# A change to a kernel

A Trainium2 kernel in raw Bass. Each change is traced through the code before it is run; then its result is given, and at the end why.

## The inputs

From the reference program:

~~~python
kernel_name = 'mk_flamingo_gated_d4_seqx_r8_16d327'
~~~

The reference program's inputs, by name, type and shape:

~~~text
x: float32 [4, 512, 128]
ctx_1024: float32 [4, 77, 128]
mask_SxS2_bk0: bool [512, 77]
mask_BxS2_ik0: int32 [4, 77]
mask_BxS2_if1: int32 [4, 77]
g_xattn: float32 [4]
g_ffn: float32 [4]
L0_xattn_Wq: float32 [128, 128]
L0_xattn_bq: float32 [128]
L0_xattn_Wk: float32 [128, 128]
L0_xattn_bk: float32 [128]
L0_xattn_Wv: float32 [128, 128]
L0_xattn_bv: float32 [128]
L0_xattn_Wo: float32 [128, 128]
L0_xattn_bo: float32 [128]
L0_ffn_Win: float32 [128, 64]
L0_ffn_bin_: float32 [64]
L0_ffn_W1: float32 [64, 16]
L0_ffn_b1: float32 [64, 16]
L0_ffn_W2: float32 [64, 16]
L0_ffn_b2: float32 [64]
L0_ffn_Wout: float32 [64, 128]
L0_ffn_bout: float32 [128]
L1_xattn_Wq: float32 [128, 128]
L1_xattn_bq: float32 [128]
L1_xattn_Wk: float32 [128, 128]
L1_xattn_bk: float32 [128]
L1_xattn_Wv: float32 [128, 128]
L1_xattn_bv: float32 [128]
L1_xattn_Wo: float32 [128, 128]
L1_xattn_bo: float32 [128]
L1_xattn_w1: float32 [64, 3]
L1_xattn_b1: float32 [64]
L1_xattn_w2: float32 [64, 64]
L1_xattn_b2: float32 [64]
L1_xattn_w3: float32 [1, 64]
L1_xattn_b3: float32 [1]
L1_ffn_router_w: float32 [128, 4]
L1_ffn_router_b: float32 [4]
L1_ffn_w1: float32 [4, 128, 512]
L1_ffn_w3: float32 [4, 128, 512]
L1_ffn_w2: float32 [4, 512, 128]
L2_xattn_Wq: float32 [128, 128]
L2_xattn_bq: float32 [128]
L2_xattn_Wk: float32 [128, 128]
L2_xattn_bk: float32 [128]
L2_xattn_Wv: float32 [128, 128]
L2_xattn_bv: float32 [128]
L2_xattn_Wo: float32 [128, 128]
L2_xattn_bo: float32 [128]
L2_ffn_gate_w: float32 [8, 128]
L2_ffn_rms_w: float32 [128]
L2_ffn_W1: float32 [8, 352, 128]
L2_ffn_W2: float32 [8, 352, 128]
L2_ffn_W3: float32 [8, 128, 352]
L3_xattn_W: float32 [128, 128]
L3_xattn_diagonal: float32 [128]
L3_ffn_W_experts: float32 [8, 128, 128]
L3_ffn_b_experts: float32 [8, 128]
L3_ffn_W_router: float32 [8, 128]
L3_ffn_b_router: float32 [8]
~~~

## The kernel

This version passes the check below. Parts that the changes do not touch are left out, as marked.

~~~python
import math
from contextlib import ExitStack
import concourse.bass as bass
from concourse import mybir
F32 = mybir.dt.float32
F32R = mybir.dt.float32r
BF16 = mybir.dt.bfloat16
ALU = mybir.AluOpType
ACT = mybir.ActivationFunctionType
AX = mybir.AxisListType
P = 128
T = 4
N = P * T
B = 4
STREAMS = 2
S2 = 77
H = 16
HD = 8
G = 4
J = H // G
ROOT = float(HD) ** -0.5
OFF = float(2.0 ** 100)
PAD = -3.0e38
# ... lines 24 to 33 left out
EMAX = 8
QK = 96
LG = 16
# ... lines 37 to 46 left out
    def up(self, *key, by=1):
        self.total += by
        self.counts[key] = self.total
        return (self.sem, by)
    def at(self, *key):
        return (self.sem, self.seen[key] if self.seen else 1)
def build(nc, a, out, seen, counts):
    with ExitStack() as ctx:
        sems = []
        def sb(name, shape, dt=F32):
            return ctx.enter_context(nc.sbuf_tensor(name, shape, dt))
# ... lines 58 to 61 left out
        bank = [ctx.enter_context(nc.psum_tensor(f"bank{i}", [P, 512], F32)) for i in range(8)]
        ident = sb("ident", [P, P])
# ... lines 64 to 68 left out
        ones = sb("ones", [P, P])
# ... lines 70 to 78 left out
        bcol = sb("bcol", [P, 3, 2, G])
# ... lines 80 to 96 left out
        m1_w2 = sb("m1_w2", [P, MOE1, F1 // P, P])
        m2_router = sb("m2_router", [P, MOE2])
        m2_rms = sb("m2_rms", [P, 1])
        m2_w1 = sb("m2_w1", [P, MOE2 * F2])
        m2_w2 = sb("m2_w2", [P, MOE2 * F2])
        m2_w3 = sb("m2_w3", [P, MOE2, 3, P])
        m3_router = sb("m3_router", [P, MOE3])
        m3_rb = sb("m3_rb", [1, MOE3])
        m3_w = sb("m3_w", [P, MOE3, P])
# ... lines 106 to 111 stand in the diff
            nat1 = [tmp(f"nat1{i}", [P, P]) for i in range(3)]
            Wq = [tmp(f"Wq{l}", [P, P]) for l in range(3)]
            Wk = [tmp(f"Wk{l}", [P, P]) for l in range(3)]
            nat_in = tmp("nat_in", [P, M0])
            natwo = tmp("natwo", [P, P])
            brow = tmp("brow", [1, 2, 3, P])
            nat3x = tmp("nat3x", [P, P])
            nat_t1 = tmp("nat_t1", [64, 3])
            nat_t2 = tmp("nat_t2", [64, 64])
# ... lines 121 to 135 left out
            zeroed = sig("zeroed")
# ... lines 137 to 230 left out
            def _(pool):
                pool.memset(ident[:], 0.0)
                pool.memset(ones[:], 1.0)
                pool.memset(quad[:], 1.0)
                pool.memset(minus_half[:], -0.5)
                pool.memset(onesb[:], 1.0).then_inc(*zeroed.up("all"))
                pool.wait_ge(*zeroed.at("all"))
                pool.affine_select(out=ident[:], in_=ident[:], compare_op=ALU.not_equal, fill=1.0, base=0,
                                   pattern=[[-1, P]], channel_multiplier=1).then_inc(*const.up("ident"))
                pool.affine_select(out=quad_b[:], in_=quad[:], compare_op=ALU.is_ge, fill=0.0, base=0,
                                   pattern=[[-32, 4], [-HD, J]], channel_multiplier=1).then_inc(*const.up("quad_low"))
# ... lines 242 to 247 stand in the diff
                dve.wait_ge(*landed["mask"].at("all"))
                dve.tensor_copy(mf[:], m8[:]).then_inc(*folded.up("mask8"))
                dve.wait_ge(*folded.at("mask8"))
                dve.tensor_scalar(mf[:], mf[:], -1.0, OFF, ALU.add, ALU.mult).then_inc(*folded.up("mask"))
                dve.wait_ge(*folded.at("mask"))
                dve.tensor_copy(mask_q[:], mf[:])
                dve.wait_ge(*landed["turn"].at("all"))
                dve.tensor_tensor(nat_f0[:, 3, :].rearrange("c (m i) -> c m i", i=I0),
                                  nat_f0[:, 0, :].rearrange("c (m i) -> c m i", i=I0),
                                  nat_bin[:].unsqueeze(2).to_broadcast([C0, M0 // C0, I0]), ALU.mult) \
                    .then_inc(*folded.up("binw"))
                dve.wait_ge(*folded.at("binw"))
                dve.tensor_tensor(nat_f0[:, 3, :], nat_f0[:, 3, :], nat_f0[:, 1, :], ALU.add).then_inc(*folded.up("b1"))
                dve.wait_ge(*const.at("ident"))
                dve.tensor_copy(identb[:], ident[:])
                for pick, e in ((pick1, MOE1), (pick2, MOE2)):
                    dve.tensor_tensor(pick[:], ident[0:2 * e, 0:e], ident[0:2 * e, e:2 * e], ALU.add)
                dve.wait_ge(*const.at("quad"))
                dve.tensor_reduce(hmask[:], quad[:].rearrange("p q j -> p j q"), AX.X, ALU.add)
# ... lines 267 to 275 left out
                for l in range(3):
                    for wide, w in ((WqR, Wq), (WkR, Wk)):
                        dve.tensor_copy(wide[l][:].rearrange("p g (q c) -> p g q c", c=32),
                                        w[l][:].rearrange("p (g c) -> p g c", c=32).unsqueeze(2).to_broadcast([P, G, 4, 32]))
                dve.tensor_copy(f0_in[:].rearrange("p (m i) -> p m i", i=I0), nat_in[:].unsqueeze(2).to_broadcast([P, M0, I0]))
                for c in range(C0):
                    dve.tensor_scalar(f0_out[:, c, :], f0_out[:, c, :], f0_cols[:, 2, c:c + 1], None, ALU.mult)
                dve.wait_ge(*turned.at("columns"))
                dve.tensor_copy(bcol[:], bank[0][:, 0:24].rearrange("p (l i g) -> p l i g", l=3, i=2))
                dve.tensor_tensor(f0_bias[:], bank[0][:, 24:25], f0_bout[:], ALU.add)
                for f, s in enumerate((ROOT / (N * S2), -ROOT / N, 1.0 / (N * (S2 - 1)))):
                    dve.tensor_scalar(t_w1b[:, f, :], bank[1][:, f * 64:(f + 1) * 64], s, None, ALU.mult)
            @block.tensor
            def _(pe):
                pe.wait_ge(*const.at("ident"))
                for i, (load, row) in enumerate(groups):
# ... lines 292 to 298 left out
                    for src, dst, at in row:
                        k, m = src.shape
                        op = pe.transpose(bank[i % 8][0:m, at:at + k], src, ident[0:k, 0:k])
                    op.then_inc(*turned.up(i))
                last = len(groups) - 1
                for i in range(max(0, last - 7), last + 1):
                    pe.wait_ge(*(keptA if i % 2 else keptD).at(i))
                pe.wait_ge(*landed["small"].at("all"))
                for l in range(3):
                    for i in range(2):
                        for g in range(G):
                            c = (l * 2 + i) * G + g
                            for q in range(4):
                                pe.matmul(bank[0][32 * q:32 * q + 32, c:c + 1], brow[0:1, i, l, 32 * g:32 * g + 32],
                                          ones[0:1, 0:1], start=True, stop=True, tile_position=(0, 32 * q))
                pe.matmul(bank[0][:, 24:25], f0_wout[:], f0_b2[:], start=True, stop=True)
                for f in range(3):
                    op = pe.matmul(bank[1][:, f * 64:(f + 1) * 64], ident[0:3, f:f + 1].to_broadcast([3, P]), t_w1T[:], start=True, stop=True)
                op.then_inc(*turned.up("columns"))
        main(nc, a, out, dict(locals()))
def main(nc, a, out, v):
    ctx, sb, sig, bank = v["ctx"], v["sb"], v["sig"], v["bank"]
    ident, identb = v["ident"], v["identb"]
    quad, hmask, ones, onesb, minus_half, gates_col = (v[n] for n in (
        "quad", "hmask", "ones", "onesb", "minus_half", "gates_col"))
    WqR, WkR, Wv, Wo, rows, bcol, W3x, diag = (v[n] for n in ("WqR", "WkR", "Wv", "Wo", "rows", "bcol", "W3x", "diag"))
    t_w1b, t_b1, t_b2, t_w2T, t_w3, t_b3 = (v[n] for n in ("t_w1b", "t_b1", "t_b2", "t_w2T", "t_w3", "t_b3"))
    f0_in, f0_out, f0_cols, f0_bias = (v[n] for n in ("f0_in", "f0_out", "f0_cols", "f0_bias"))
# ... lines 327 to 332 stand in the diff
    def two(name, shape, dt=F32):
        return [sb(f"{name}{s}", shape, dt) for s in range(STREAMS)]
    x = two("x", [P, T, P])
    ctxn = two("ctxn", [S2, P])
    ctxT = two("ctxT", [P, S2])
    xf = two("xf", [P, N])
# ... lines 339 to 347 stand in the diff
    mr_i = two("mr_i", [1, 2, S2], mybir.dt.int32)
    mk = two("mk", [S2, 4])
# ... lines 350 to 356 stand in the diff
    gp = two("gp", [P, T, 2 * EMAX])
    gs = two("gs", [P, 2, T])
    gT = two("gT", [2 * EMAX, N], F32R)
    x2r = two("x2r", [P, 2, S2])
    nm3 = two("nm3", [P, T])
    nmT3 = two("nmT3", [1, N])
    xn = sb("xn", [P, T, P])
    Ksp = sb("Ksp", [P, G, S2])
    qsum = sb("qsum", [P, G])
# ... lines 366 to 368 left out
    x1r = [Os[:, s, :] for s in range(STREAMS)]
    rden = sb("rden", [P, G, T, J])
    att = sb("att", [P, T, P])
    attT = sb("attT", [P, N])
    oT = sb("oT", [P, N])
    hb = [sb(f"hb{i}", [P, N]) for i in range(3)]
    xw = [sb(f"xw{i}", [P, N]) for i in range(2)]
    Eb = sb("Eb", [P, 2, J * S2])
    Eq = sb("Eq", [P, 2, J * S2])
# ... lines 378 to 393 stand in the diff
    to_clear = range(mine[0], mine[1] + 1)
    xv = a["x"].rearrange("(i s) (p t) d -> i s p t d", s=STREAMS, t=T)
    ov = out.rearrange("(i s) (p t) d -> i s p t d", s=STREAMS, t=T)
    cv = a["ctx_1024"].rearrange("(i s) k d -> i s k d", s=STREAMS)
    ik = a["mask_BxS2_ik0"].rearrange("(i s) k -> i s k", s=STREAMS)
    jf = a["mask_BxS2_if1"].rearrange("(i s) k -> i s k", s=STREAMS)
    MHA = ("A0", "A1", "A2")
    NS = T * G
    chunks = {"F1": [(e, i, o, m) for e in range(MOE1) for i, (o, m) in enumerate(pieces(F1))],
              "F2": [(e, i, o, m) for e in range(MOE2) for i, (o, m) in enumerate(pieces(F2))]}
    Q0 = 5
    S0 = Q0 + G
    S1 = S0 + NS
    RING = (1, 0, 4)
    def steps_pre(k):
        if k in MHA:
            return S1 + (13 if k == "A1" else 3)
        return 5 if k == "F0" else 11
    def steps_main(k):
        return {"A": H + 4, "F": 0}[k[0]] if k in MHA else {"A3": 3, "F0": C0 + 4, "F3": MOE3 + 3}.get(k) or len(chunks[k]) + 3
# ... lines 414 to 427 left out
    it = ctx.enter_context(nc.Fori(0, B // STREAMS))
    with nc.Block() as block:
        @block.sync
        def _(sp):
            for s in range(STREAMS):
# ... lines 433 to 437 left out
            for s in range(STREAMS):
                sp.wait_ge(*done_x.at(UNITS - STREAMS + s))
                sp.dma_start(ov[it, s], x[s][:]).then_inc(*stored.up(s, by=16))
            sp.wait_ge(*stored.at(STREAMS - 1))
        @block.gpsimd
        def _(pool):
            def pre(u):
                s, k = u % STREAMS, kind(u)
                pool.wait_ge(*mv_s.at(u))
                pool.tensor_scalar_add(rstd[s][:, 0, :], mv[s][:, :, 1], LN_EPS).then_inc(*rs_s.up(u, "eps"))
                pool.wait_ge(*rs_s.at(u, "eps"))
                pool.tensor_tensor(rstd[s][:, 1, :], rstd[s][:, 0, :], minus_half[:], ALU.pow).then_inc(*rs_s.up(u))
                if k == "F2":
                    pool.wait_ge(*rs_s.at(u))
                    pool.tensor_tensor(rstd[s][:, 2, :], rstd[s][:, 1, :], rstd[s][:, 1, :], ALU.mult).then_inc(*rs_s.up(u, "sq"))
                    pool.wait_ge(*rs_s.at(u, "sq"))
                    pool.tensor_tensor(rstd[s][:, 2, :], rstd[s][:, 2, :], mv[s][:, :, 1], ALU.mult).then_inc(*rs_s.up(u, "ms"))
                    pool.wait_ge(*rs_s.at(u, "ms"))
                    pool.tensor_scalar_add(rstd[s][:, 2, :], rstd[s][:, 2, :], RMS_EPS).then_inc(*rs_s.up(u, "ms_eps"))
                    pool.wait_ge(*rs_s.at(u, "ms_eps"))
                    pool.tensor_tensor(rstd[s][:, 3, :], rstd[s][:, 2, :], minus_half[:], ALU.pow).then_inc(*rs_s.up(u, "rms"))
                for i in range(steps_pre(k)):
                    if k == "A1" and S0 + 3 <= i < S1 + 3:
                        n = i - S0 - 3
                        pool.wait_ge(*eexp.at(u, n))
                        if n >= 2:
                            pool.wait_ge(*temp.at(u, "sums", n - 2))
                        pool.tensor_tensor(Eq[:, n % 2, :], Eb[:, n % 2, :], Eb[:, n % 2, :], ALU.mult).then_inc(*esq.up(u, n))
                    yield
# ... lines 467 to 483 stand in the diff
            def pre(u):
                s, k = u % STREAMS, kind(u)
                l = int(k[1])
                def normalized():
                    act.wait_ge(*xT_ps.at(u, T - 1))
                    act.activation(xf[s][:], bank[4][:], ACT.Copy, scale=m2_rms[:, 0:1] if k == "F2" else 1.0) \
                        .then_inc(*xf_s.up(u))
                for i in range(steps_pre(k)):
                    if k in MHA:
                        if i == 1 and k == "A0":
                            act.wait_ge(*ctx_ps.at(s))
                            act.activation(ctxT[s][:], bank[1][:, 0:S2], ACT.Copy).then_inc(*ctx_t.up(s))
                        if i == 3:
                            if u >= 1 and kind(u - 1) == k:
                                act.wait_ge(*kt_s.at(u - 1, J - 1))
# ... lines 499 to 507 stand in the diff
                        if i == 4:
                            normalized()
                        if Q0 < i <= Q0 + G:
# ... lines 511 to 524 stand in the diff
                                                    accum_out=Z[:, 0, t, g * J + j:g * J + j + 1])
                            op.then_inc(*eexp.up(u, n))
                        if i == S1 + 2:
                            act.wait_ge(*nmps.at(u))
                            for g in range(G):
                                act.activation(Qs[s][QK:QK + H, g, :], bank[4][QK:QK + H, :], ACT.Copy).then_inc(*nmT_s.up(u, g))
                        if i == S1 + 6:
                            act.wait_ge(*tps.at(u, 0))
                            act.activation(hid[:, 0, :], bank[0][0:64, 0:H], ACT.Gelu, bias=t_b1[:, 0:1]).then_inc(*tact.up(u, 0))
                        if i == S1 + 8:
                            act.wait_ge(*tps.at(u, 1))
                            act.activation(hid[:, 1, :], bank[1][0:64, 0:H], ACT.Gelu, bias=t_b2[:, 0:1]).then_inc(*tact.up(u, 1))
                        if i == S1 + 11:
                            act.wait_ge(*temp.at(u, "clip"))
                            act.activation(invt[:, 1, :], invt[:, 0, :], ACT.Exp, scale=-1.0).then_inc(*tact.up(u, 2))
# ... lines 540 to 544 left out
                    elif k == "A3":
                        if i == 6:
                            act.wait_ge(*qps.at(u, 0))
                            act.activation(x1r[s], bank[0][:], ACT.Relu).then_inc(*qhi.up(u, 0))
# ... lines 549 to 551 left out
                    elif k in router:
                        E = router[k][2]
                        if i == 7:
                            act.wait_ge(*less.at(u))
                            act.activation(gw[s][:, :, 0:E], gw[s][:, :, 0:E], ACT.Exp).then_inc(*ge.up(u))
                        if i == 10:
                            act.wait_ge(*gps.at(u))
                            act.activation(gT[s][0:2 * E, :], bank[4][0:2 * E, :], ACT.Copy).then_inc(*gT_s.up(u))
                    yield
            def body(u):
                s, k = u % STREAMS, kind(u)
                l = int(k[1])
                if k in MHA:
# ... lines 565 to 569 left out
                    for h in range(H):
# ... lines 571 to 573 left out
                        if l == 1:
                            act.wait_ge(*temp.at(u, "invt"))
                        act.activation(PT[h % NPT][:], bank[(2, 3, 5)[h % 3]][0:S2, :], ACT.Exp,
                                       scale=invt[:, 2, h:h + 1] if l == 1 else ROOT,
                                       bias=mk[s][:, 2:3] if l == 2 else 0.0).then_inc(*pt.up(u, h))
# ... lines 579 to 589 left out
                if k == "A3":
                    act.wait_ge(*st.at(u, 0))
                    act.activation(PT[0][:], bank[2][0:S2, :], ACT.Exp, bias=mk[s][:, 3:4]).then_inc(*pt.up(u, 0))
# ... lines 593 to 596 left out
                if k == "F0":
                    for c in range(C0):
# ... lines 599 to 601 left out
                        act.activation(hb[c % 3][:], bank[(2, 3, 6)[c % 3]][:], ACT.Relu, scale=f0_cols[:, 0, c:c + 1],
                                       bias=f0_cols[:, 1, c:c + 1]).then_inc(*chkA.up(u, c))
# ... lines 604 to 616 left out
                act.activation(oT[:], bank[5][:], ACT.Identity, bias=f0_bias[:, 0:1] if k == "F0" else 0.0) \
# ... lines 618 to 623 left out
        def _(dve):
            def pre(u):
                s, k = u % STREAMS, kind(u)
                l = int(k[1])
                def statistics():
                    if u < STREAMS:
                        dve.wait_ge(*in_x[s].at("all"))
                    else:
                        dve.wait_ge(*done_x.at(u - STREAMS))
                    for t in range(T):
                        dve.bn_stats(stats[s][:, t, :], x[s][:, t, :]).then_inc(*stat_s.up(u, t))
                    for t in range(T):
                        dve.wait_ge(*stat_s.at(u, t))
                        op = dve.bn_aggr(mv[s][:, t, :], stats[s][:, t, :])
                    op.then_inc(*mv_s.up(u))
                def masks():
                    dve.wait_ge(*in_mask[s].at(1, 1))
                    dve.tensor_copy(mk[s][:, 0:1], mk_i[s][:, 0:1])
                    dve.tensor_copy(mk[s][:, 3:4], mk_i[s][:, 1:2])
                    dve.tensor_copy(mr_f[s][:], mr_i[s][:]).then_inc(*msk.up("raw", s))
                    dve.wait_ge(*msk.at("raw", s))
                    dve.tensor_scalar(mk[s][:, 1:2], mk[s][:, 0:1], 0.0, None, ALU.not_equal)
                    dve.tensor_scalar(mk[s][:, 3:4], mk[s][:, 3:4], -1.0, 1.0e4, ALU.add, ALU.mult)
                    dve.tensor_scalar(mr_f[s][:, 0, :], mr_f[s][:, 0, :], 0.0, None, ALU.not_equal).then_inc(*msk.up("kept", s))
                    dve.wait_ge(*msk.at("kept", s))
# ... lines 649 to 655 stand in the diff
                    dve.wait_ge(*rs_s.at(u))
                    if u >= 1:
                        dve.wait_ge(*xT_ps.at(u - 1, T - 1))
                    for t in range(T):
                        dve.tensor_scalar(xn[:, t, :], x[s][:, t, :], mv[s][:, t, 0:1], rstd[s][:, 1, t:t + 1],
                                          ALU.subtract, ALU.mult).then_inc(*xn_s.up(u, t))
                    if k == "F2":
                        for t in range(T):
                            dve.wait_ge(*xn_s.at(u, t))
                            dve.scalar_tensor_tensor(out=x[s][:, t, :], in0=xn[:, t, :], scalar=gates_col[:, 1, 2:3],
                                                     in1=x[s][:, t, :], op0=ALU.mult, op1=ALU.add).then_inc(*xn_s.up(u, t, "x"))
                        dve.wait_ge(*rs_s.at(u, "rms"))
                        for t in range(T):
                            dve.wait_ge(*xn_s.at(u, t, "x"))
                            dve.tensor_scalar(xn[:, t, :], xn[:, t, :], rstd[s][:, 3, t:t + 1], None, ALU.mult) \
# ... lines 671 to 677 stand in the diff
                    for t in range(T):
                        dve.max(top[s][:, t, :], lg[s][:, t, :]).then_inc(*lg_s.up(u, "top", t))
                    dve.wait_ge(*lg_s.at(u, "top", T - 1))
                    dve.tensor_tensor(gw[s][:, :, 0:E], lg[s][:, :, 0:E], top[s][:, :, 0:1].to_broadcast([P, T, E]),
                                      ALU.subtract).then_inc(*less.up(u))
                    dve.memset(top[s][:, :, 2:8], PAD).then_inc(*lg_s.up(u, "two"))
                    dve.wait_ge(*lg_s.at(u, "two"))
                    for t in range(T):
                        dve.match_replace(rep[s][:, t, :], in_to_replace=top[s][:, t, :], in_values=lg[s][:, t, :],
                                          imm_value=-PAD).then_inc(*lg_s.up(u, "rep", t))
                    dve.wait_ge(*lg_s.at(u, "rep", T - 1))
                    dve.tensor_tensor(rep[s][:, :, 0:E], rep[s][:, :, 0:E], lg[s][:, :, 0:E], ALU.not_equal) \
                        .then_inc(*lg_s.up(u, "sel"))
                def weigh_experts(E):
                    dve.wait_ge(*ge.at(u))
                    dve.wait_ge(*lg_s.at(u, "sel"))
                    if k == "F3":
                        dve.tensor_reduce(gs[s][:, 0, :], gw[s][:, :, 0:E], AX.X, ALU.add).then_inc(*lg_s.up(u, "sum"))
                        dve.wait_ge(*lg_s.at(u, "sum"))
                    dve.tensor_tensor(gw[s][:, :, 0:E], gw[s][:, :, 0:E], rep[s][:, :, 0:E], ALU.mult) \
                        .then_inc(*lg_s.up(u, "kept"))
                    dve.wait_ge(*lg_s.at(u, "kept"))
                    if k != "F3":
                        dve.tensor_reduce(gs[s][:, 0, :], gw[s][:, :, 0:E], AX.X, ALU.add).then_inc(*lg_s.up(u, "sum"))
# ... lines 702 to 704 left out
                    dve.tensor_tensor(gw[s][:, :, 0:E], gw[s][:, :, 0:E],
                                      gs[s][:, 1, :].unsqueeze(2).to_broadcast([P, T, E]), ALU.mult) \
                        .then_inc(*lg_s.up(u, "whole"))
                    dve.wait_ge(*lg_s.at(u, "whole"))
                    dve.tensor_copy(gp[s][:, :, 0:E].bitcast(F32R), gw[s][:, :, 0:E]).then_inc(*lg_s.up(u, "high"))
                    dve.wait_ge(*lg_s.at(u, "high"))
                    dve.tensor_tensor(gp[s][:, :, E:2 * E], gw[s][:, :, 0:E], gp[s][:, :, 0:E], ALU.subtract) \
                        .then_inc(*lg_s.up(u, "gates"))
                for i in range(steps_pre(k)):
# ... lines 714 to 719 left out
                    if k in MHA:
                        if i == 4:
                            dve.wait_ge(*ksp.at(u, G - 1))
                            for g in range(G):
                                dve.scalar_tensor_tensor(out=Ksp[32:64, g, :], in0=bank[0][32:64, g * S2:(g + 1) * S2],
                                                         scalar=bcol[32:64, l, 1, g:g + 1], in1=Ksp[32:64, g, :],
                                                         op0=ALU.add, op1=ALU.subtract).then_inc(*klo.up(u, g))
                        if i == 5:
                            dve.wait_ge(*klo.at(u, G - 1))
                            ktv = KT[s][0:QK].rearrange("p (g j) k -> p g j k", j=J)
                            for j in range(J):
                                dve.tensor_scalar(ktv[:, :, j, :], Ksp[0:QK], hmask[0:QK, j:j + 1], None, ALU.mult) \
                                    .then_inc(*kt_s.up(u, j))
                        if Q0 + 2 <= i < Q0 + 2 + G:
                            g = i - Q0 - 2
                            dve.wait_ge(*qhi.at(u, g))
                            dve.scalar_tensor_tensor(out=Qs[s][64:QK, g, :], in0=bank[RING[g % 3]][64:QK, :],
                                                     scalar=bcol[64:QK, l, 0, g:g + 1], in1=Qs[s][64:QK, g, :].bitcast(F32),
                                                     op0=ALU.add, op1=ALU.subtract).then_inc(*qlo.up(u, g))
                        if S0 < i <= S1:
                            n = i - S0 - 1
                            t, g = n // G, n % G
                            dve.wait_ge(*sps.at(u, n))
# ... lines 743 to 758 stand in the diff
                            dve.tensor_reduce(feat[:, 1, :], nm[s][:].rearrange("p t h -> p h t"), AX.X, ALU.add)
                            dve.tensor_tensor(pk[0:QK], qsum[0:QK], ksum[s][0:QK], ALU.mult).then_inc(*temp.up(u, "pk"))
                            dve.wait_ge(*temp.at(u, "inv"))
                            dve.tensor_tensor(zt[:, 1], Z[:, 1], zt[:, 0], ALU.mult).then_inc(*temp.up(u, "z1"))
                            dve.wait_ge(*temp.at(u, "z1"))
                            dve.tensor_tensor(zt[:, 1], zt[:, 1], zt[:, 0], ALU.mult).then_inc(*temp.up(u, "z2"))
                            dve.wait_ge(*temp.at(u, "z2"))
                            dve.tensor_scalar(zt[:, 1], zt[:, 1], 1.0 / S2, None, ALU.subtract).then_inc(*temp.up(u, "z3"))
                            dve.tensor_tensor(feat[:, 0, :].rearrange("p (g j) -> p g j", j=J),
                                              pk[:].unsqueeze(2).to_broadcast([P, G, J]),
                                              quad[:, 0:1, :].to_broadcast([P, G, J]), ALU.mult)
                            dve.wait_ge(*temp.at(u, "z3"))
                            dve.tensor_reduce(feat[:, 2, :], zt[:, 1].rearrange("p t h -> p h t"), AX.X, ALU.add) \
                                .then_inc(*temp.up(u, "feat"))
                        if i == S1 + 10:
                            dve.wait_ge(*tps.at(u, 2))
                            dve.tensor_scalar(invt[:, 0, :], bank[0][0:S2, 0:H], t_b3[:, 0:1], LOG_T_MIN, ALU.add, ALU.max) \
                                .then_inc(*temp.up(u, "low"))
                            dve.wait_ge(*temp.at(u, "low"))
                            dve.tensor_scalar(invt[:, 0, :], invt[:, 0, :], LOG_T_MAX, None, ALU.min).then_inc(*temp.up(u, "clip"))
                        if i == S1 + 12:
                            dve.wait_ge(*tact.at(u, 2))
                            if u >= 1 and kind(u - 1) == k:
                                dve.wait_ge(*pt.at(u - 1, H - 1))
                            dve.tensor_scalar(invt[:, 2, :], invt[:, 1, :], 0.5, None, ALU.mult).then_inc(*temp.up(u, "invt"))
                    elif k == "A3":
                        if i == 5:
                            dve.wait_ge(*x2_s.at(u))
                            dve.tensor_scalar(x2r[s][:, 1, :], x2r[s][:, 0, :], diag[:, 0:1], None, ALU.mult).then_inc(*qlo.up(u, 1))
                        if i == 8:
                            dve.wait_ge(*sps.at(u, 0))
                            dve.tensor_reduce(nm3[s][:], bank[1][:, 0:T * S2].rearrange("p (t k) -> p t k", k=S2), AX.X, ALU.max,
                                              negate=True).then_inc(*nm_s.up(u, 0))
                    elif k in router:
                        E = router[k][2]
                        if i == 6:
                            two_largest(E)
                        if i == 8:
                            weigh_experts(E)
                    yield
            def body(u):
                s, k = u % STREAMS, kind(u)
                l = int(k[1])
                gate = gates_col[:, 0 if k[0] == "A" else 1, l:l + 1]
                def residual(src, after):
                    dve.wait_ge(*after.at(u))
                    dve.scalar_tensor_tensor(out=x[s][:].rearrange("p t d -> p (t d)"), in0=src[:], scalar=gate,
                                             in1=x[s][:].rearrange("p t d -> p (t d)"), op0=ALU.mult, op1=ALU.add) \
                        .then_inc(*done_x.up(u))
                if k in MHA:
                    def divide(g):
# ... lines 810 to 813 left out
                        dve.reciprocal(rden[:, g], turned[:, :, :, HD]).then_inc(*norm.up(u, g, "inv"))
                        dve.wait_ge(*norm.at(u, g, "inv"))
                        dve.tensor_tensor(att[:, :, 32 * g:32 * g + 32].rearrange("p t (j d) -> p t j d", d=HD),
                                          turned[:, :, :, 0:HD], rden[:, g].unsqueeze(3).to_broadcast([P, T, J, HD]),
                                          ALU.mult).then_inc(*norm.up(u, g))
# ... lines 819 to 829 left out
                if k == "A3":
# ... lines 831 to 834 left out
                    dve.tensor_scalar(gs[s][:, 1, :], gs[s][:, 0, :], gate, None, ALU.mult).then_inc(*x3_s.up(u, "gate"))
# ... lines 836 to 841 left out
                    op.then_inc(*done_x.up(u))
# ... lines 843 to 847 left out
                if k in chunks:
                    def share(e):
                        dve.wait_ge(*wbps.at(u, e))
                        dve.tensor_tensor(xw[e % 2][:], xf[s][:], bank[7][:], ALU.mult).then_inc(*xw_s.up(u, e))
                    share(0)
                    for n, (e, i, o, m) in enumerate(chunks[k]):
                        dve.wait_ge(*chkA.at(u, n))
                        dve.wait_ge(*chk.at(u, n))
                        dve.tensor_tensor(hb[n % 3][0:m, :], hb[n % 3][0:m, :], bank[(2, 3, 6)[(2 * n + 1) % 3]][0:m, :],
                                          ALU.mult).then_inc(*chkV.up(u, n))
# ... lines 858 to 860 left out
                if k == "F3":
                    for e in range(MOE3):
# ... lines 863 to 865 left out
                        dve.tensor_tensor(xw[e % 2][:], xf[s][:], bank[(2, 7)[e % 2]][:], ALU.mult).then_inc(*xw_s.up(u, e))
# ... lines 867 to 873 left out
        def _(pe):
            reader = {}
# ... lines 876 to 879 left out
            def pre(u):
                s, k = u % STREAMS, kind(u)
                l = int(k[1])
                def transpose_x():
                    free(4)
                    for t in range(T):
                        pe.wait_ge(*(xn_s.at(u, t, "y") if k == "F2" else xn_s.at(u, t)))
                        pe.transpose(bank[4][:, t * P:(t + 1) * P], xn[:, t, :], ident[:]).then_inc(*xT_ps.up(u, t))
                    reader[4] = (xf_s, u)
                for i in range(steps_pre(k)):
                    if k in MHA:
                        if i == 0 and k == "A0":
                            pe.wait_ge(*in_ctx[s].at("all"))
                            free(1)
                            pe.transpose(bank[1][:, 0:S2], ctxn[s][:], ident[0:S2, 0:S2]).then_inc(*ctx_ps.up(s))
                            reader[1] = (ctx_t, s)
                        if i == 2:
                            free(0)
                            pe.wait_ge(*ctx_t.at(s))
                            for g in range(G):
                                op = pe.matmul(bank[0][:, g * S2:(g + 1) * S2], WkR[l][:, g, :], ctxT[s][:], start=True, stop=True)
                            op.then_inc(*kps.up(u))
                            reader[0] = (klo, u, G - 1)
                            free(1)
                            pe.matmul(bank[1][0:S2, 0:P], ctxT[s][:], Wv[l][:], start=True, stop=False)
                            pe.matmul(bank[1][0:S2, 0:P], ones[0:1, 0:S2], rows[0:1, 0, l, :], start=False, stop=True) \
                                .then_inc(*vps.up(u))
                            reader[1] = (vp_s, u)
                        if i == 3:
                            transpose_x()
                        if Q0 <= i < S0:
                            g = i - Q0
                            b = RING[g % 3]
                            pe.wait_ge(*xf_s.at(u))
                            free(b)
                            pe.matmul(bank[b][:], WqR[l][:, g, :], xf[s][:], start=True, stop=True).then_inc(*qps.up(u, g))
                            reader[b] = (qlo, u, g)
                        if S0 <= i < S1:
                            n = i - S0
                            t, g = n // G, n % G
                            b = RING[(G + n) % 3]
                            free(b)
                            if n == 0:
                                pe.wait_ge(*kt_s.at(u, J - 1))
# ... lines 924 to 926 left out
                            op = pe.matmul(dst, Qs[s][0:QK, g, t * P:(t + 1) * P],
                                           KT[s][0:QK, J * g:J * g + J, :].rearrange("p h k -> p (h k)"),
                                           start=True, stop=l == 1)
                            if l == 0:
                                op = pe.matmul(dst, identb[:], mask_q[:, t:t + 1, :].to_broadcast([P, J, S2]),
                                               start=False, stop=True)
                            if l == 2:
                                pe.wait_ge(*msk.at("all", s))
# ... lines 935 to 941 stand in the diff
                            for t in range(T):
                                op = pe.matmul(bank[4][QK:QK + H, t * P:(t + 1) * P], nm[s][:, t, :], ident[:],
                                               start=True, stop=True, tile_position=(0, QK))
                            op.then_inc(*nmps.up(u))
                            reader[4] = (nmT_s, u, G - 1)
                        if i == S1 + 5:
                            free(0)
                            pe.wait_ge(*temp.at(u, "feat"))
                            for f in range(3):
                                op = pe.matmul(bank[0][0:64, 0:H], t_w1b[:, f, :], feat[:, f, :], start=f == 0, stop=f == 2)
                            op.then_inc(*tps.up(u, 0))
                        if i == S1 + 7:
                            free(1)
                            pe.wait_ge(*tact.at(u, 0))
                            pe.matmul(bank[1][0:64, 0:H], t_w2T[:], hid[:, 0, :], start=True, stop=True).then_inc(*tps.up(u, 1))
                        if i == S1 + 9:
                            pe.wait_ge(*tact.at(u, 1))
                            pe.matmul(bank[0][0:S2, 0:H], t_w3[:, 0:1].to_broadcast([64, S2]), hid[:, 1, :],
                                      start=True, stop=True).then_inc(*tps.up(u, 2))
                            reader[0] = (temp, u, "low")
                            reader[1] = (tact, u, 1)
                    elif i == 3:
                        transpose_x()
                        if k == "A3":
                            free(1)
                            pe.matmul(bank[1][:, 0:S2], W3x[:], ctxT[s][:], start=True, stop=True).then_inc(*qps.up(u, 1))
                            reader[1] = (x2_s, u)
                    elif k == "A3":
                        if i == 5:
                            free(0)
                            pe.wait_ge(*xf_s.at(u))
                            pe.matmul(bank[0][:], W3x[:], xf[s][:], start=True, stop=True).then_inc(*qps.up(u, 0))
                            reader[0] = (qhi, u, 0)
                        if i == 7:
                            free(1)
                            pe.wait_ge(*qlo.at(u, 1))
                            pe.wait_ge(*qhi.at(u, 0))
# ... lines 979 to 983 left out
                            reader[1] = (nm_s, u, 0)
                        if i == 9:
                            free(4)
                            pe.wait_ge(*nm_s.at(u, 0))
# ... lines 988 to 990 left out
                            reader[4] = (nmT_s, u)
                    elif k in router:
                        w, b, E = router[k]
                        if i == 5:
                            free(0)
                            pe.wait_ge(*xf_s.at(u))
                            for t in range(T):
                                dst = bank[0][:, t * E:(t + 1) * E]
                                op = pe.matmul(dst, xf[s][:, t * P:(t + 1) * P], w[:], start=True, stop=b is None)
                                if b is not None:
                                    op = pe.matmul(dst, ones[0:1, 0:P], b[:], start=False, stop=True)
                            op.then_inc(*lps.up(u))
                            reader[0] = (lg_s, u, "logits")
                        if i == 9:
                            free(4)
                            pe.wait_ge(*lg_s.at(u, "gates"))
                            for t in range(T):
                                op = pe.transpose(bank[4][0:2 * E, t * P:(t + 1) * P], gp[s][:, t, 0:2 * E], ident[:])
                            op.then_inc(*gps.up(u))
                            reader[4] = (gT_s, u)
                    yield
            def body(u):
                s, k = u % STREAMS, kind(u)
                l = int(k[1])
                if k in MHA:
                    vals = VM[s] if l == 2 else VP[s]
                    def weigh(g):
# ... lines 1018 to 1022 left out
                                           start=True, stop=True, tile_position=(0, 32 * j))
                        op.then_inc(*ops.up(u, g))
                        reader[6 + g % 2] = (os_s, u, g)
                    def turn(g):
                        free(6 + g % 2)
                        for t in range(T):
                            op = pe.transpose(bank[6 + g % 2][:, t * P:(t + 1) * P], Os[:, g % 2, t * P:(t + 1) * P], ident[:])
                        op.then_inc(*tops.up(u, g))
                        reader[6 + g % 2] = (norm, u, g)
# ... lines 1032 to 1039 stand in the diff
                        pe.wait_ge(*nmT_s.at(u, h // J))
                        pe.matmul(dst, KT[s][:, h, :], Qs[s][:, h // J, :], start=l != 0, stop=True).then_inc(*st.up(u, h))
                        reader[b] = (pt, u, h)
                        if h % J == 0 and h:
                            weigh(h // J - 1)
                        if h % J == 2 and h > J:
                            turn(h // J - 1)
                        yield
                    weigh(G - 1)
# ... lines 1049 to 1053 left out
                    for t in range(T):
                        op = pe.transpose(bank[6][:, t * P:(t + 1) * P], att[:, t, :], ident[:])
                    op.then_inc(*aps.up(u))
                    reader[6] = (at_s, u)
# ... lines 1058 to 1060 left out
                    for t in range(T):
                        dst = bank[7][:, t * P:(t + 1) * P]
                        pe.matmul(dst, attT[:, t * P:(t + 1) * P], Wo[l][:], start=True, stop=False)
                        op = pe.matmul(dst, ones[0:1, 0:P], rows[0:1, 1, l, :], start=False, stop=True)
                    op.then_inc(*ft.up(u))
                    reader[7] = (done_x, u)
                    yield
                    return
                if k == "A3":
# ... lines 1070 to 1072 left out
                    pe.matmul(bank[2][0:S2, :], ones[0:1, 0:S2], nmT3[s][:], start=False, stop=True).then_inc(*st.up(u, 0))
                    reader[2] = (pt, u, 0)
# ... lines 1075 to 1078 left out
                    for t in range(T):
                        pe.matmul(bank[6][:, t * P:(t + 1) * P], PT[0][:, t * P:(t + 1) * P], ctxn[s][:], start=True, stop=True)
                        op = pe.matmul(bank[7][:, t:t + 1], PT[0][:, t * P:(t + 1) * P], ones[0:S2, 0:1], start=True, stop=True)
# ... lines 1082 to 1086 left out
                if k == "F0":
# ... lines 1088 to 1093 left out
                    pe.wait_ge(*xf_s.at(u))
# ... lines 1095 to 1105 left out
                if k in chunks:
                    todo = chunks[k]
                    E = router[k][2]
# ... lines 1109 to 1204 left out
~~~

## The check

Each version is built for the chip and then run in the instruction-level simulator with its race detector on. The run must end, and the outputs must be finite and agree with the reference within bounds. A version can fail by a data race, a semaphore race, a deadlock, NaN or inf, wrong values, a read of memory that it has not written, or a refusal by the build. The simulator fills memory that was never written with NaN and refuses most reads of bytes that still belong to an earlier tile.

## Change 1, to the kernel above

~~~diff
--- before.py
+++ after.py
@@ -106,6 +106,11 @@
         m3_b = sb("m3_b", [2 * MOE3, P])
         mask_q = sb("mask_q", [P, T, S2], BF16)
         mask_k = sb("mask_k", [S2, N], BF16)
+        KT = [sb(f"KT{s}", [QK + H, H, S2], F32R) for s in range(STREAMS)]
+        VP = [sb(f"VP{s}", [S2, H, 32]) for s in range(STREAMS)]
+        VM = [sb(f"VM{s}", [S2, H, 32]) for s in range(STREAMS)]
+        lg = [sb(f"lg{s}", [P, T, LG]) for s in range(STREAMS)]
+        pk = sb("pk", [P, G])
         with ExitStack() as pro:
             def tmp(name, shape, dt=F32):
                 return pro.enter_context(nc.sbuf_tensor(name, shape, dt))
@@ -242,6 +247,18 @@
                 pool.wait_ge(*const.at("quad_low"))
                 pool.affine_select(out=quad[:], in_=quad_b[:], compare_op=ALU.is_ge, fill=0.0, base=HD - 1,
                                    pattern=[[32, 4], [HD, J]], channel_multiplier=-1).then_inc(*const.up("quad"))
+                for s in range(STREAMS):
+                    pool.memset(lg[s][:], PAD)
+                    pool.memset(VM[s][:], 0.0)
+                    pool.memset(VP[s][:], 0.0).then_inc(*zeroed.up("values", s))
+                    pool.wait_ge(*zeroed.at("values", s))
+                    pool.memset(VP[s][:, :, HD:HD + 1], 1.0)
+                pool.memset(pk[:], 0.0).then_inc(*zeroed.up("last"))
+                pool.wait_ge(*zeroed.at("last"))
+                for s in range(STREAMS):
+                    pool.tensor_copy(KT[s][QK:QK + H, :, :], ident[QK:QK + H, QK:QK + H].unsqueeze(2).to_broadcast([H, H, S2])) \
+                        .then_inc(*zeroed.up("heads", s))
+                    pool.wait_ge(*zeroed.at("heads", s))
             @block.vector
             def _(dve):
                 dve.wait_ge(*zeroed.at("all"))
@@ -327,6 +344,7 @@
     mask_q, mask_k = v["mask_q"], v["mask_k"]
     router = {"F1": (v["m1_router"], v["m1_rb"], MOE1), "F2": (v["m2_router"], None, MOE2),
               "F3": (v["m3_router"], v["m3_rb"], MOE3)}
+    KT, VP, VM, lg, pk = (v[n] for n in ("KT", "VP", "VM", "lg", "pk"))
     pick = {"F1": v["pick1"], "F2": v["pick2"], "F3": v["pick2"]}
     m1_w1, m1_w3, m1_w2, m2_w1, m2_w2, m2_w3, m2_rms, m3_w, m3_b = (v[n] for n in (
         "m1_w1", "m1_w3", "m1_w2", "m2_w1", "m2_w2", "m2_w3", "m2_rms", "m3_w", "m3_b"))
@@ -339,9 +357,6 @@
     stats = two("stats", [P, T, 6])
     mv = two("mv", [P, T, 2])
     rstd = two("rstd", [P, 4, T])
-    KT = two("KT", [QK + H, H, S2], F32R)
-    VP = two("VP", [S2, H, 32])
-    VM = two("VM", [S2, H, 32])
     Qs = two("Qs", [QK + H, G, N], F32R)
     nm = two("nm", [P, T, H])
     mk_i = two("mk_i", [S2, 2], mybir.dt.int32)
@@ -350,7 +365,6 @@
     mr_f = two("mr_f", [1, 2, S2])
     mr = two("mr", [1, 2, S2], BF16)
     ksum = two("ksum", [P, G])
-    lg = two("lg", [P, T, LG])
     top = two("top", [P, T, 8])
     rep = two("rep", [P, T, LG])
     gw = two("gw", [P, T, EMAX])
@@ -378,16 +392,15 @@
     Z = sb("Z", [P, 2, T, H])
     nms = sb("nms", [P, T, H])
     feat = sb("feat", [P, 3, H])
-    pk = sb("pk", [P, G])
     zt = sb("zt", [P, 2, T, H])
     hid = sb("hid", [64, 2, H])
     invt = sb("invt", [S2, 3, H])
     in_x, in_ctx, in_mask = ([sig(f"{n}{i}") for i in range(STREAMS)] for n in ("in_x", "in_ctx", "in_mask"))
-    (ctx_ps, ctx_t, stat_s, mv_s, rs_s, xn_s, xT_ps, xf_s, done_x, kps, ksp, klo, kt_s, vps, vp_s, zero_s, msk,
+    (ctx_ps, ctx_t, stat_s, mv_s, rs_s, xn_s, xT_ps, xf_s, done_x, kps, ksp, klo, kt_s, vps, vp_s, msk,
      qps, qhi, qlo, sps, nm_s, nmps, nmT_s, esub, eexp, esq, temp, tps, tact, st, pt, ops, os_s, tops, norm, aps,
      at_s, lps, lg_s, less, ge, gps, gT_s, wbps, xw_s, chk, chkA, chkV, fps, oT_s, ft, x2_s, x3_s, stored) = (
         sig(n) for n in (
-            "ctx_ps ctx_t stat_s mv_s rs_s xn_s xT_ps xf_s done_x kps ksp klo kt_s vps vp_s zero_s msk "
+            "ctx_ps ctx_t stat_s mv_s rs_s xn_s xT_ps xf_s done_x kps ksp klo kt_s vps vp_s msk "
             "qps qhi qlo sps nm_s nmps nmT_s esub eexp esq temp tps tact st pt ops os_s tops norm aps "
             "at_s lps lg_s less ge gps gT_s wbps xw_s chk chkA chkV fps oT_s ft x2_s x3_s stored").split())
     mine = sorted(s.num for s in (in_x[0].sem, stored.sem))
@@ -467,17 +480,6 @@
             def body(u):
                 for _ in range(steps_main(kind(u))):
                     yield
-            pool.memset(pk[:], 0.0)
-            for s in range(STREAMS):
-                pool.memset(VP[s][:], 0.0)
-                pool.memset(VM[s][:], 0.0).then_inc(*zero_s.up("values", s))
-                pool.wait_ge(*zero_s.at("values", s))
-                pool.memset(VP[s][:, :, HD:HD + 1], 1.0)
-                pool.memset(lg[s][:], PAD).then_inc(*zero_s.up("ones", s))
-                pool.wait_ge(*zero_s.at("ones", s))
-                pool.tensor_copy(KT[s][QK:QK + H, :, :], ident[QK:QK + H, QK:QK + H].unsqueeze(2).to_broadcast([H, H, S2])) \
-                    .then_inc(*zero_s.up(s))
-                pool.wait_ge(*zero_s.at(s))
             run(pre, body)
         @block.scalar
         def _(act):
@@ -499,9 +501,9 @@
                             act.wait_ge(*kps.at(u))
                             for g in range(G):
                                 act.activation(Ksp[:, g, :].bitcast(F32R), bank[0][:, g * S2:(g + 1) * S2], ACT.Identity,
-                                               bias=bcol[:, l, 1, g:g + 1], accum_out=ksum[s][:, g:g + 1]).then_inc(*ksp.up(u, g))
+                                               bias=bcol[:, l, 1, g:g + 1],
+                                               accum_out=ksum[s][:, g:g + 1] if l == 1 else None).then_inc(*ksp.up(u, g))
                             act.wait_ge(*vps.at(u))
-                            act.wait_ge(*zero_s.at(s))
                             act.activation(VP[s][:, :, 0:HD] if l != 2 else VM[s][:, :, 0:HD],
                                            bank[1][0:S2, 0:P].rearrange("p (h d) -> p h d", d=HD), ACT.Copy,
                                            scale=mk[s][:, 1:2] if l == 2 else 1.0).then_inc(*vp_s.up(u))
@@ -511,14 +513,17 @@
                             g = i - Q0 - 1
                             act.wait_ge(*qps.at(u, g))
                             act.activation(Qs[s][0:QK, g, :], bank[RING[g % 3]][0:QK, :], ACT.Identity, bias=bcol[0:QK, l, 0, g:g + 1],
-                                           accum_out=qsum[0:QK, g:g + 1]).then_inc(*qhi.up(u, g))
+                                           accum_out=qsum[0:QK, g:g + 1] if l == 1 else None).then_inc(*qhi.up(u, g))
                         if l == 1 and S0 + 2 <= i < S1 + 2:
                             n = i - S0 - 2
                             t, g = n // G, n % G
                             act.wait_ge(*esub.at(u, n))
                             if n >= 2:
                                 act.wait_ge(*esq.at(u, n - 2))
-                            for j in range(J):
+                                act.wait_ge(*temp.at(u, "sums", n - 2))
+                            if n % 2:
+                                op = act.activation(Eb[:, 1, :], Eb[:, 1, :], ACT.Exp, scale=ROOT)
+                            for j in range(0 if n % 2 else J):
                                 op = act.activation(Eb[:, n % 2, j * S2:(j + 1) * S2],
                                                     bank[RING[(G + n) % 3]][:, j * S2:(j + 1) * S2], ACT.Exp, scale=ROOT,
                                                     bias=nms[:, t, g * J + j:g * J + j + 1],
@@ -649,7 +654,6 @@
                     dve.tensor_scalar(mk[s][:, 2:3], mk[s][:, 1:2], -1.0, OFF, ALU.add, ALU.mult)
                     dve.tensor_scalar(mr[s][:, 0, :], mr_f[s][:, 0, :], -1.0, OFF, ALU.add, ALU.mult)
                     dve.tensor_scalar(mr[s][:, 1, :], mr_f[s][:, 1, :], -1.0, 1.0e4, ALU.add, ALU.mult)
-                    dve.wait_ge(*zero_s.at(s))
                     dve.tensor_copy(VM[s][:, :, HD:HD + 1], mk[s][:, 1:2].unsqueeze(2).to_broadcast([S2, H, 1])) \
                         .then_inc(*msk.up("all", s))
                 def normalize():
@@ -671,7 +675,6 @@
                                 .then_inc(*xn_s.up(u, t, "y"))
                 def two_largest(E):
                     dve.wait_ge(*lps.at(u))
-                    dve.wait_ge(*zero_s.at(s))
                     dve.tensor_copy(lg[s][:, :, 0:E], bank[0][:, 0:T * E].rearrange("p (t e) -> p t e", e=E)) \
                         .then_inc(*lg_s.up(u, "logits"))
                     dve.wait_ge(*lg_s.at(u, "logits"))
@@ -743,16 +746,30 @@
                             dve.tensor_reduce(nm[s][:, t, J * g:J * g + J],
                                               bank[RING[(G + n) % 3]][:, 0:J * S2].rearrange("p (h k) -> p h k", k=S2),
                                               AX.X, ALU.max, negate=True).then_inc(*nm_s.up(u, n))
-                            if l == 1:
-                                dve.wait_ge(*nm_s.at(u, n))
-                                dve.tensor_scalar(nms[:, t, J * g:J * g + J], nm[s][:, t, J * g:J * g + J], ROOT, None, ALU.mult) \
-                                    .then_inc(*esub.up(u, n))
-                        if l == 1 and S0 + 4 <= i < S1 + 4:
-                            n = i - S0 - 4
+                        if l == 1 and S0 + 3 <= i < S1 + 3:
+                            n = i - S0 - 3
                             t, g = n // G, n % G
+                            if n % 2:
+                                dve.wait_ge(*eexp.at(u, n))
+                                dve.tensor_reduce(Z[:, 0, t, J * g:J * g + J], Eb[:, 1, :].rearrange("p (h k) -> p h k", k=S2),
+                                                  AX.X, ALU.add)
                             dve.wait_ge(*esq.at(u, n))
                             dve.tensor_reduce(Z[:, 1, t, J * g:J * g + J], Eq[:, n % 2, :].rearrange("p (h k) -> p h k", k=S2),
                                               AX.X, ALU.add).then_inc(*temp.up(u, "sums", n))
+                        if l == 1 and S0 < i <= S1:
+                            n = i - S0 - 1
+                            t, g = n // G, n % G
+                            dve.wait_ge(*nm_s.at(u, n))
+                            if n % 2 == 0:
+                                dve.tensor_scalar(nms[:, t, J * g:J * g + J], nm[s][:, t, J * g:J * g + J], ROOT, None, ALU.mult) \
+                                    .then_inc(*esub.up(u, n))
+                            else:
+                                if n >= 2:
+                                    dve.wait_ge(*temp.at(u, "sums", n - 2))
+                                dve.tensor_tensor(Eb[:, 1, :].rearrange("p (h k) -> p h k", k=S2),
+                                                  bank[RING[(G + n) % 3]][:, 0:J * S2].rearrange("p (h k) -> p h k", k=S2),
+                                                  nm[s][:, t, J * g:J * g + J].unsqueeze(2).to_broadcast([P, J, S2]), ALU.add) \
+                                    .then_inc(*esub.up(u, n))
                         if i == S1 + 4:
                             dve.wait_ge(*temp.at(u, "sums", NS - 1))
                             dve.reciprocal(zt[:, 0], Z[:, 0]).then_inc(*temp.up(u, "inv"))
@@ -935,7 +952,7 @@
                                 op = pe.matmul(dst, onesb[:], mr[s][0:1, 0:1, :].to_broadcast([1, J, S2]),
                                                start=False, stop=True)
                             op.then_inc(*sps.up(u, n))
-                            reader[b] = (eexp, u, n) if l == 1 else (nm_s, u, n)
+                            reader[b] = (nm_s, u, n) if l != 1 else (esub, u, n) if n % 2 else (eexp, u, n)
                         if i == S1 + 1:
                             pe.wait_ge(*nm_s.at(u, NS - 1))
                             free(4)
@@ -1032,8 +1049,6 @@
                     for h in range(H):
                         b = (2, 3, 5)[h % 3]
                         free(b)
-                        if h == 0:
-                            pe.wait_ge(*zero_s.at(s))
                         dst = bank[b][0:S2, :]
                         if l == 0:
                             pe.matmul(dst, identb[0:S2, 0:S2], mask_k[:], start=True, stop=False)
~~~

### Trace

1. Hunks, in order.
 - KT, VP, VM, lg and pk are allocated before the `pro` stack.
 - The prologue's Pool block fills them, with new counts on `zeroed`.
 - `main` takes them from `v`; the old allocations and `zero_s` go.
 - Pool's per-pass fill inside the `nc.Fori` loop goes.
 - ACT makes `accum_out` for ksum and qsum conditional on `l == 1`, and drops `zero_s.at(s)`.
 - ACT's A1 exponential: odd n is one in-place pass over `Eb[:, 1, :]`.
 - DVE drops two `zero_s` waits. It sums Z for odd n and writes Eb for odd n.
 - PE changes `reader[b]` and drops a `zero_s` wait.

2. Space. KT costs 16·77·4 = 4928 bytes for each of two streams, VP and VM 2048 each per stream, lg 256 per stream, pk 16. That is 18576 bytes a partition. The main phase held them already; only the prologue grows. Its visible temporaries are mostly 512-byte tiles, while main adds Qs (16384), hb (6144), x, xf and gT (4096 each). Some temporaries are left out, so no total can be formed; nothing printed points to overflow.

3. Prologue fill. Does `pool.memset(VP[s][:, :, HD:HD + 1], 1.0)` follow the zero fill? VP's zero fill raises `("values", s)` and Pool waits for it. With "all" = 1, the counts are values0 = 2, values1 = 3, last = 4, heads0 = 5, heads1 = 6. All come from Pool, so each threshold has one ordered meaning. The ones in VP[1] precede the pk fill that raises `last`, which Pool waits for.

4. The KT copy reads ident at partitions 96..111. Was that block finished? Pool passed `const.at("quad_low")`, raised after "ident" on the same signal. Output and input both sit on core 6's partitions. Shape [16, 16, 77] matches `KT[s][QK:QK + H, :, :]`, and the operand is SBUF, legal for Pool.

5. Temporaries do not alias these buffers, since allocation precedes `pro`. The removed `zero_s` waits protected fills that now lie in an earlier Block; the final Pool wait at heads1 = 6 covers them before Pool leaves it.

6. A1 pipeline, n = 0. DVE takes nm, writes nms and raises esub(0). ACT exponentiates four pieces from the bank with accumulation into Z, and PE's reader is eexp(0). For n = 1 DVE waits nm_s(1), adds nm to bank scores into `Eb[:, 1, :]` and raises esub(1). ACT waits esub(1), then exponentiates in place with ROOT, giving exp(ROOT·(s − max)). One PSUM input and SBUF nm is legal on DVE.

7. n = 3, DVE step i = S0 + 4. The sums block runs first with n = 1: it waits eexp(1), reduces Eb, waits esq(1), raises sums(1). The esub block then waits sums(1) and overwrites Eb[1]. Pool's read of Eb[1] finished by esq(1). ACT at n = 3 waits esub(3), esq(1) and sums(1). Both slots are protected.

8. Is there a cycle? DVE at step S0+1+n needs sps(n), then eexp(n−2) and esq(n−2). sps(n) needs the bank of n−3, released by esub or eexp of n−3. eexp(n−2) needs esub(n−2), issued one DVE step earlier, and sums(n−4), earlier still. Every need points backwards. Last trip n = 15: esub(15) comes at S1, and sums(15) at S1+2, before the wait at S1+4. Its bank is RING[19 % 3] = 0, freed for S1+5 by esub(15).

9. Z[:, 0] even entries come from ACT; esq(14) implies eexp(14), so `reciprocal(zt[:, 0], Z[:, 0])` sees them. nms is used only for even n. ksum and qsum are visibly read only by the A1 product, where `l == 1` still fills them.

10. What did the per-pass fill restore? The loop is `nc.Fori(0, B // STREAMS)`, so 4 // 2 = 2 passes. For VP, only columns 0:HD are rewritten; VM gets 0:HD and HD; KT gets rows 0:QK; pk gets 0:QK. The constants of these survive.

11. lg is different. `two_largest(E)` writes `lg[s][:, :, 0:E]`, but `dve.max(top[s][:, t, :], lg[s][:, t, :])` reads all 16 columns. Columns E..15 must hold PAD. E differs by kind if MOE1, MOE2 and MOE3 differ. Their values are left out.

12. What do printed lines say about them? `for pick, e in ((pick1, MOE1), (pick2, MOE2))` builds two matrices from `ident[0:2 * e, 0:e]` and `ident[0:2 * e, e:2 * e]`. The result depends on e alone. F3 reuses `pick2`, so MOE3 = MOE2, and equal counts share a matrix. A separate pick1 then points to MOE1 ≠ MOE2. No printed line refills lg between units.

13. Under that reading, the passing version needs the smaller count before the larger within a pass, so MOE1 < MOE2, with EMAX = 8 the likely larger one. In pass 1, F1 sees PAD above MOE1, then F2 and F3 write columns up to MOE2. In pass 2 the old code refilled PAD; now F1 finds F3's logits of the previous pass in columns MOE1..MOE2−1. With unequal counts in any order, a two-pass cycle meets this somewhere.

14. Consequence. A stale logit can take one or both of the two largest places. match_replace then marks a stale column, while `rep[:, :, 0:E]` covers live ones only. Where both winners are stale, every kept weight is 0, and for k ≠ "F3" the `tensor_reduce` follows that product, so gs = 0. The lines making `gs[s][:, 1, :]` are left out, but the value normalises the weights; a reciprocal of 0 times weight 0 gives NaN. Across 512 tokens a stream, some token should have both winners stale. Left unchecked, the NaN would enter gp, the transpose and the gate matmuls. Tokens with one stale winner give finite wrong gates.

15. Weighing. The Eb[1] hand-over is the riskiest new access in the pipeline and is closed by `dve.wait_ge(*temp.at(u, "sums", n - 2))`. The hoisted lg fill is the fault expected, on every schedule, in the second pass, provided MOE1 ≠ MOE2 as the two picks suggest. The forecast is NaN from a zero gate sum; finite wrong values are the next possibility, and a pass follows if the counts are equal.

Verdict before the run: it produces NaN or inf (chance of passing: 40 in 100).

### Result

The version produced NaN or inf.

~~~text
NonfiniteError: gs0 has 76 nonfinite elements, 3.7109375%
~~~

## Trying a fix

Steps 11 to 14 found this fault: `gs0` is stream 0's `gs`, and its 76 nonfinite elements are likely second-pass F1 gate sums of zero, inverted. The repair must make columns E to 15 hold PAD at each `dve.max`. `two_largest` does so just before the logits arrive.

~~~diff
--- before.py
+++ after.py
@@ -676,4 +676,5 @@
                 def two_largest(E):
                     dve.wait_ge(*lps.at(u))
+                    dve.memset(lg[s][:, :, E:LG], PAD)
                     dve.tensor_copy(lg[s][:, :, 0:E], bank[0][:, 0:T * E].rearrange("p (t e) -> p t e", e=E)) \
                         .then_inc(*lg_s.up(u, "logits"))
~~~

Columns E to 15 hold PAD for every router unit, so stale logits cannot win. The memset is earlier in DVE order than the copy that raises "logits", which `dve.max` awaits; its columns are disjoint from the copy's. No count or buffer is added. Earlier reads of `lg` were followed by DVE waits. The remaining risk is a second fault in the A1 exponential path that the NaN stop hid, or a bound missed by its changed rounding. Chance of passing: 87 in 100.

The patched version passed the check.

The run confirms that restored PAD cures the fault: columns E to 15 are rewritten before every `dve.max`. It does not show which router or lines gave the nonfinite values; "likely second-pass F1" and "inverted" rest on left-out lines. The patched version was not run on a chip. It gives up part of the hoist, since DVE now fills `lg` in each router unit and the prologue's fill is redundant; Pool's old per-pass place, with the DVE wait on that fill put back, would also do.

## Why change 1 failed

The rule comes from the code: `dve.max(top[s][:, t, :], lg[s][:, t, :])` reads all LG = 16 columns, while the logits copy writes only `0:E`. Before the change, `pool.memset(lg[s][:], PAD)` inside the `nc.Fori` loop restored the rest in each pass.

The message's 3.7109375% implies 2048 elements, which fits `gs[s][:, 1, :].unsqueeze(2).to_broadcast([P, T, E])` if E = 4. That read takes each value four times, so the 76 elements are then 19 distinct values, not 76 gate sums as the text before the patch has it. A chip would be harmed too: the stale logits follow from the program's own writes.

The trace in hindsight. The forecast was right, decided by steps 11 to 14. Step 4 is false in "core 6's partitions": operands starting at partition 96 are served from core 0, whereas ident's rows 96 to 111 were written by core 6 in an operation starting at 0; the `quad_low` wait orders the two. Step 8 is false in "issued one DVE step earlier": esub(n−2) comes at S0 + n − 1, two steps before S0 + 1 + n. No cycle follows. Steps 12 and 13 guessed MOE1 < MOE2 and the unit order from `pick1` and `pick2`; the message's percentage fits a router with E = 4, and the input list gives the counts (`L1_ffn_router_w` is [128, 4], `L2_ffn_gate_w` [8, 128]), but the patch, which serves any E below 16, does not tell. Step 14 rested on the left-out reciprocal. The risk to Eb[1] is settled only for the simulator, by the patched version's pass.

To carry over. When a fill moves out of a loop, list for each buffer which elements later units overwrite and which are read at full width; a constant survives only where no unit of any kind writes, the widest one included.
